# A change to a kernel

A Trainium2 kernel in raw Bass. Each change is traced through the code before it is run; then its result is given, and at the end why.

## The inputs

From the reference program:

~~~python
kernel_name = 'mk_cond_resid_d2_seqx_r4_108ae1'
~~~

The reference program's inputs, by name, type and shape:

~~~text
x: float32 [8, 256, 1024]
condB_coeff: float32 [8]
itok_B_6_15: int32 [8]
mask_Bx4096x4096_ik1: int32 [8, 1024, 1024]
L0_cond_W: float32 [1024, 1024]
L0_cond_b: float32 [1024]
L1_cond_base_weight: float32 [1024, 1024]
L1_cond_base_bias: float32 [1024]
L1_cond_lora_A_w: float32 [32, 16, 1024]
L1_cond_lora_B_w: float32 [32, 1024, 16]
~~~

## The kernel

This version passes the check below.

~~~python
from contextlib import ExitStack
import concourse.bass as bass
from concourse import mybir
F32 = mybir.dt.float32
F32R = mybir.dt.float32r
I32 = mybir.dt.int32
ALU = mybir.AluOpType
ACT = mybir.ActivationFunctionType
P = 128
Q = 32
HALF = 512
def two_layer_kernel(nc, x, coeff, ids, mask, W0, b0, W1, b1, lora_a, lora_b, out):
    NB, S, D = x.shape
    NL, R, _ = lora_a.shape
    KT = D // P
    TG = HALF // P
    ST = S // P
    NS = NB * KT
    MS = 4
    WS = 3
    W0S = 3
    W1S = 2
    assert (NB, S, D, R) == (8, 256, 1024, 16) and NB * R == P
    Z0, L1B, HB, TB = 0, 4, 6, (5, 7)
    units = [("w0", 0, 0, 0), ("w0", 0, 1, 1), ("x", 0, 0, 2), ("x", 1, 0, 3), ("x", 0, 1, 6), ("x", 1, 1, 7),
             ("w0", 1, 0, 0), ("w0", 1, 1, 1), ("w1", 0, 0, 2), ("w1", 0, 1, 3)]
    units += [("a", 0, h, TB[h]) for h in range(2)]
    for n in range(1, KT):
        if n + 1 < KT:
            units += [("w0", n + 1, h, TB[h]) for h in range(2)]
        if n == 4:
            units += [("b", 0, h, TB[h]) for h in range(2)]
        units += [("w1", n, h, TB[h]) for h in range(2)]
    number = {u[:3]: n for n, u in enumerate(units)}
    def copied(u):
        return sum(v[0] == "w0" for v in units[:u + 1])
    def parted(u):
        return sum(v[0] in ("w1", "a", "b") for v in units[:u + 1])
    def x_split(b, g):
        return 4 + 2 * (b - 1) + 2 - g
    def first_split(st, g):
        return 2 * g + st + 1
    def l1_bank(n):
        return L1B if n < KT else L1B + (n + 1) % 2
    with ExitStack() as ctx:
        def sb(name, shape, dt=F32):
            return ctx.enter_context(nc.sbuf_tensor(name, shape, dt))
        def sem(name):
            return ctx.enter_context(nc.semaphore(name))
        w0t = sb("w0t", [P, KT, KT, P])
        w1hi = sb("w1hi", [P, KT, D], F32R)
        w1lo = sb("w1lo", [P, KT, D], F32R)
        whi = sb("whi", [P, WS, KT, P], F32R)
        wlo = sb("wlo", [P, WS, KT, P], F32R)
        wm = sb("wm", [P, MS, D])
        xraw_at = nc.sbuf_base
        xraw = sb("xraw", [P, S // Q, S])
        xrows = nc.alloc_sbuf_tensor_at("xrows", [P, ST, D], F32, offset=xraw_at)
        xt = sb("xt", [P, TG, S])
        xhl_at = nc.sbuf_base
        xhl = sb("xhl", [P, 2, KT, 2 * S], F32R)
        w0raw = nc.alloc_sbuf_tensor_at("w0raw", [P, W0S, D], F32, offset=xhl_at + KT * 2 * S * 4)
        bsort = nc.alloc_sbuf_tensor_at("bsort", [P, KT, P], F32, offset=xhl_at + KT * 2 * S * 4 + W0S * D * 4)
        yhl = sb("yhl", [P, 2, 2 * S], F32R)
        ysum_at = nc.sbuf_base
        ysum = sb("ysum", [P, 2, S])
        b0row = nc.alloc_sbuf_tensor_at("b0row", [KT, P], F32, offset=ysum_at)
        zst_at = nc.sbuf_base
        zst = sb("zst", [P, 4, HALF])
        w1raw = nc.alloc_sbuf_tensor_at("w1raw", [P, W1S, KT, P], F32, offset=zst_at)
        abraw = sb("abraw", [P, D])
        bt = sb("bt", [P, D], F32R)
        ht = sb("ht", [P, S], F32R)
        at = sb("at", [P, KT, (NB + 3) * 2 * R], F32R)
        bhl_at = nc.sbuf_base
        bhl = sb("bhl", [P, 2, D], F32R)
        b1raw = nc.alloc_sbuf_tensor_at("b1raw", [1, D], F32, offset=bhl_at)
        b1lo = nc.alloc_sbuf_tensor_at("b1lo", [1, D], F32R, offset=bhl_at)
        b1hi = nc.alloc_sbuf_tensor_at("b1hi", [1, D], F32R, offset=bhl_at + D * 4)
        ident = sb("ident", [P, P])
        b0col = sb("b0col", [P, KT])
        cs = sb("cs", [P, NB])
        id_row = sb("id_row", [1, NB], I32)
        ps = ctx.enter_context(nc.psum_tensor("ps", [P, 8, HALF], F32))
        ids_in = sem("ids_in")
        coeff_in = sem("coeff_in")
        b0_in = sem("b0_in")
        b1_in = sem("b1_in")
        x_in = sem("x_in")
        rows_in = [sem(f"rows_in{st}") for st in range(ST)]
        mask_in = [sem(f"mask_in{s}") for s in range(MS)]
        w0_in = [sem(f"w0_in{c}") for c in range(KT)]
        w1_in = [sem(f"w1_in{s}") for s in range(W1S)]
        a_in = sem("a_in")
        b_in = sem("b_in")
        bias_moved = sem("bias_moved")
        bt_in = sem("bt_in")
        z_stored = [sem(f"z_stored{j}") for j in range(4)]
        ident_set = sem("ident_set")
        consts_set = sem("consts_set")
        w0_eyed = sem("w0_eyed")
        w1_eyed = sem("w1_eyed")
        b0_turned = sem("b0_turned")
        b0_moved = sem("b0_moved")
        b_sorted = sem("b_sorted")
        unit_turned = sem("unit_turned")
        w0_copied = sem("w0_copied")
        parts_hi = sem("parts_hi")
        parts_lo = sem("parts_lo")
        bias_hi = sem("bias_hi")
        bias_lo = sem("bias_lo")
        x_turned = sem("x_turned")
        x_hi = sem("x_hi")
        x_lo = sem("x_lo")
        sign_made = sem("sign_made")
        w_made = sem("w_made")
        w_hi = sem("w_hi")
        w_lo = sem("w_lo")
        l1_done = sem("l1_done")
        y_half = sem("y_half")
        y_made = sem("y_made")
        y_hi = sem("y_hi")
        y_lo = sem("y_lo")
        l2_done = sem("l2_done")
        h_done = sem("h_done")
        h_hi = sem("h_hi")
        h_lo = sem("h_lo")
        z_done = sem("z_done")
        z_moved_act = sem("z_moved_act")
        z_moved_dve = sem("z_moved_dve")
        block = ctx.enter_context(nc.Block())
        def part_views(u, part):
            kind, c, h, bank = units[u]
            src = ps[:, bank, :]
            if kind == "w1":
                return (w1hi, w1lo)[part][:, c, h * HALF:(h + 1) * HALF], src
            if kind == "a":
                dst = at[:, 4 * h:4 * h + 4, 0:2 * P].rearrange("p k (b two r) -> p k b two r", b=NB, two=2)
                return dst[:, :, :, part, :], src.rearrange("p (k b r) -> p k b r", k=4, b=NB)
            dst = bhl[:, part, :].rearrange("p (m o) -> p o m", o=KT)[:, 4 * h:4 * h + 4, :]
            return dst, src.rearrange("p (o m) -> p o m", o=4)
        @block.sync
        def _(sp):
            def load_mask(n):
                b, c = divmod(n, KT)
                s = n % MS
                if n >= MS:
                    sp.wait_ge(w_lo, n - MS + 1)
                src = mask[b].rearrange("(p k) o -> p k o", k=KT)[:, :, c * P:(c + 1) * P]
                dst = wm[:, s, :].bitcast(I32).rearrange("p (k o) -> p k o", k=KT)
                sp.dma_start(dst, src).then_inc(mask_in[s], 16)
            def load_x(b):
                if b == 1:
                    sp.wait_ge(unit_turned, number["x", 1, 1] + 1)
                else:
                    sp.wait_ge(x_turned, 2 * (b - 1))
                for a in range(4):
                    src = x[b, :, a * S:(a + 1) * S].rearrange("(n q) f -> q n f", q=Q)
                    sp.dma_start(xraw[a * Q:(a + 1) * Q, :, :], src).then_inc(x_in, 16)
            def load_w0(c):
                s = c % W0S
                if c >= W0S:
                    sp.wait_ge(unit_turned, number["w0", c - W0S, 1] + 1)
                sp.dma_start(w0raw[:, s, :], W0[c * P:(c + 1) * P, :]).then_inc(w0_in[c], 16)
            def load_w1(c):
                s = c % W1S
                if c >= W1S:
                    sp.wait_ge(unit_turned, number["w1", c - W1S, 1] + 1)
                src = W1.rearrange("(m p) k -> p m k", p=P)[:, :, c * P:(c + 1) * P]
                sp.dma_start(w1raw[:, s, :, :], src).then_inc(w1_in[s], 16)
            def move_bias():
                sp.wait_ge(consts_set, 1)
                sp.wait_ge(bias_hi, 1)
                sp.dma_start(bt[80:81, :].bitcast(F32), b1hi[:, :].bitcast(F32)).then_inc(bias_moved, 16)
                sp.wait_ge(bias_lo, 1)
                sp.dma_start(bt[81:82, :].bitcast(F32), b1lo[:, :].bitcast(F32)).then_inc(bias_moved, 16)
            def load_bt(b):
                if b == 0:
                    sp.wait_ge(parts_lo, parted(number["b", 0, 1]))
                else:
                    sp.wait_ge(z_done, 4 * b)
                rows = slice(b * R, (b + 1) * R)
                for r in range(0, 80, R):
                    sp.dma_start(bt[r:r + R, :].bitcast(F32), bhl[rows, 0, :].bitcast(F32)).then_inc(bt_in, 16)
                sp.dma_start(bt[96:96 + R, :].bitcast(F32), bhl[rows, 1, :].bitcast(F32)).then_inc(bt_in, 16)
            def store_z(b, st, oh):
                if oh == 0:
                    sp.wait_ge(z_moved_act, 2 * b + st + 1)
                else:
                    sp.wait_ge(z_moved_dve, 2 * b + st + 1)
                j = 2 * st + oh
                dst = out[b, st * P:(st + 1) * P, oh * HALF:(oh + 1) * HALF]
                sp.dma_start(dst, zst[:, j, :]).then_inc(z_stored[j], 16)
            load_w0(0)
            load_mask(0)
            for st in range(ST):
                sp.dma_start(xrows[:, st, :], x[0, st * P:(st + 1) * P, :]).then_inc(rows_in[st], 16)
            load_w0(1)
            load_mask(1)
            load_w1(0)
            load_w0(2)
            load_mask(2)
            load_w1(1)
            load_w0(3)
            load_mask(3)
            for n in range(NS):
                b, c = divmod(n, KT)
                if n + 4 < KT:
                    load_w0(n + 4)
                if n + 4 < NS:
                    load_mask(n + 4)
                if n + 2 < KT:
                    load_w1(n + 2)
                if n == 3:
                    move_bias()
                if n == 5:
                    load_bt(0)
                if c == 0 and b > 0:
                    for st in range(ST):
                        for oh in range(2):
                            store_z(b - 1, st, oh)
                    load_bt(b)
                if c == 3 and b + 1 < NB:
                    load_x(b + 1)
            for st in range(ST):
                for oh in range(2):
                    store_z(NB - 1, st, oh)
            for j in range(4):
                sp.wait_ge(z_stored[j], 16 * NB)
        @block.gpsimd
        def _(pool):
            def eye_w0(c):
                s = c % W0S
                pool.wait_ge(w0_in[c], 16)
                diag = w0raw[:, s, c * P:(c + 1) * P]
                nc.gpsimd.tensor_tensor(diag, diag, ident[:, :], ALU.add).then_inc(w0_eyed, 1)
            def eye_w1(c):
                s = c % W1S
                pool.wait_ge(w1_in[s], 16 * (c // W1S + 1))
                diag = w1raw[:, s, c, :]
                nc.gpsimd.tensor_tensor(diag, diag, ident[:, :], ALU.add).then_inc(w1_eyed, 1)
            def load_a(adapters):
                for e in adapters:
                    name = pool.value_load(id_row[0:1, e:e + 1], min_val=0, max_val=NL - 1)
                    src = lora_a[bass.ds(name, 1)].rearrange("e r d -> (e r) d")
                    pool.dma_start(abraw[e * R:(e + 1) * R, :], src).then_inc(a_in, 16)
            def load_b():
                pool.wait_ge(unit_turned, number["a", 0, 1] + 1)
                for e in range(NB):
                    name = pool.value_load(id_row[0:1, e:e + 1], min_val=0, max_val=NL - 1)
                    src = lora_b[bass.ds(name, 1)].rearrange("e (p o) r -> (e p) (o r)", p=P)
                    pool.dma_start(abraw[:, e * P:(e + 1) * P], src).then_inc(b_in, 16)
            def second_rows_lo(g):
                pool.wait_ge(x_hi, x_split(1, g))
                k = slice(g * TG, (g + 1) * TG)
                nc.gpsimd.tensor_tensor(xhl[:, 1, k, S:2 * S], xt[:, :, :], xhl[:, 1, k, 0:S].bitcast(F32),
                                        ALU.subtract).then_inc(x_lo, 1)
            nc.gpsimd.memset(ident[:, :], 0.0).then_inc(ident_set, 1)
            pool.wait_ge(ident_set, 1)
            nc.gpsimd.affine_select(out=ident[:, :], in_=ident[:, :], compare_op=ALU.not_equal, fill=1.0, base=0,
                                    pattern=[[-1, P]], channel_multiplier=1).then_inc(ident_set, 1)
            nc.gpsimd.memset(bt[:, :].bitcast(F32), 0.0).then_inc(consts_set, 1)
            nc.gpsimd.memset(ht[:, :].bitcast(F32), 1.0).then_inc(consts_set, 1)
            nc.gpsimd.memset(at[:, :, 2 * P:].bitcast(F32), 0.0).then_inc(consts_set, 1)
            pool.wait_ge(ident_set, 2)
            eye_w0(0)
            pool.wait_ge(ids_in, 16)
            load_a(range(0, 5))
            eye_w0(1)
            load_a(range(5, NB))
            eye_w1(0)
            eye_w0(2)
            eye_w1(1)
            eye_w0(3)
            eye_w0(4)
            eye_w1(2)
            pool.wait_ge(b1_in, 16)
            nc.gpsimd.tensor_copy(b1hi[:, :], b1raw[:, :]).then_inc(bias_hi, 1)
            pool.wait_ge(bias_hi, 1)
            nc.gpsimd.tensor_tensor(b1lo[:, :], b1raw[:, :], b1hi[:, :].bitcast(F32), ALU.subtract).then_inc(bias_lo, 1)
            eye_w0(5)
            eye_w1(3)
            load_b()
            eye_w0(6)
            eye_w1(4)
            pool.wait_ge(b_in, 16 * NB)
            nc.gpsimd.tensor_copy(bsort[:, :, :].rearrange("p o (b r) -> p o b r", b=NB),
                                  abraw[:, :].rearrange("p (b o r) -> p o b r", b=NB, o=KT)).then_inc(b_sorted, 1)
            eye_w0(7)
            eye_w1(5)
            eye_w1(6)
            second_rows_lo(1)
            eye_w1(7)
            second_rows_lo(0)
        @block.scalar
        def _(act):
            def copy_w0(c, h):
                u = number["w0", c, h]
                act.wait_ge(unit_turned, u + 1)
                nc.scalar.activation(w0t[:, c, 4 * h:4 * h + 4, :],
                                     ps[:, units[u][3], :].rearrange("p (t o) -> p t o", t=TG),
                                     ACT.Copy).then_inc(w0_copied, 1)
            def split_hi(kind, c, h):
                u = number[kind, c, h]
                act.wait_ge(unit_turned, u + 1)
                if kind == "b":
                    act.wait_ge(bias_moved, 32)
                dst, src = part_views(u, 0)
                nc.scalar.activation(dst, src, ACT.Copy).then_inc(parts_hi, 1)
            def sign(n):
                s = n % MS
                act.wait_ge(mask_in[s], 16 * (n // MS + 1))
                nc.scalar.activation(wm[:, s, :], wm[:, s, :].bitcast(I32), ACT.Copy,
                                     bias=-1.0, scale=2.0).then_inc(sign_made, 1)
            def chunk_hi(n):
                act.wait_ge(w_made, n + 1)
                if n >= WS:
                    act.wait_ge(l1_done, n - WS + 1)
                nc.scalar.activation(whi[:, n % WS, :, :], wm[:, n % MS, :].rearrange("p (k o) -> p k o", k=KT),
                                     ACT.Copy).then_inc(w_hi, 1)
            def rows_hi(b, g):
                act.wait_ge(x_turned, 2 * (b - 1) + 2 - g)
                if b == 1 and g == 1:
                    act.wait_ge(unit_turned, max(number["w0", 5, 1], number["b", 0, 1]) + 1)
                elif b == 1:
                    act.wait_ge(unit_turned, number["w0", KT - 1, 1] + 1)
                if b >= 2:
                    act.wait_ge(l1_done, KT * (b - 1))
                nc.scalar.activation(xhl[:, b % 2, g * TG:(g + 1) * TG, 0:S], xt[:, :, :], ACT.Copy).then_inc(x_hi, 1)
            def first_rows_hi(st, g):
                u = number["x", st, g]
                act.wait_ge(unit_turned, u + 1)
                nc.scalar.activation(xhl[:, 0, g * TG:(g + 1) * TG, st * P:(st + 1) * P],
                                     ps[:, units[u][3], :].rearrange("p (k m) -> p k m", k=TG),
                                     ACT.Copy).then_inc(x_hi, 1)
            def half_y(n):
                act.wait_ge(l1_done, n + 1)
                if n == 0:
                    act.wait_ge(b0_moved, 1)
                if n >= 2:
                    act.wait_ge(y_lo, n - 1)
                nc.scalar.activation(ysum[:, n % 2, :], ps[:, l1_bank(n), S:2 * S], ACT.Identity,
                                     bias=b0col[:, n % KT:n % KT + 1]).then_inc(y_half, 1)
            def y_parts_hi(n):
                act.wait_ge(y_made, n + 1)
                if n >= 2:
                    act.wait_ge(l2_done, n - 1)
                nc.scalar.activation(yhl[:, n % 2, 0:S], ysum[:, n % 2, :], ACT.Copy).then_inc(y_hi, 1)
            def h_parts_hi(b):
                act.wait_ge(h_done, b + 1)
                if b == 0:
                    act.wait_ge(consts_set, 3)
                else:
                    act.wait_ge(z_done, 4 * b)
                nc.scalar.activation(ht[0:2 * R, :], ps[0:2 * R, HB, 0:S], ACT.Copy).then_inc(h_hi, 1)
                nc.scalar.activation(ht[64:64 + R, :], ps[0:R, HB, S:2 * S], ACT.Copy).then_inc(h_hi, 1)
                act.wait_ge(h_hi, 3 * b + 1)
                nc.scalar.activation(ht[96:96 + R, :], ht[0:R, :].bitcast(F32), ACT.Copy).then_inc(h_hi, 1)
            def move_z(b, st):
                act.wait_ge(z_done, 4 * b + 2 * st + 1)
                if b > 0:
                    act.wait_ge(z_stored[2 * st], 16 * b)
                nc.scalar.activation(zst[:, 2 * st, :], ps[:, Z0 + 2 * st, :], ACT.Copy).then_inc(z_moved_act, 1)
            act.dma_start(cs[:, :], coeff.rearrange("(e b) -> e b", e=1).to_broadcast([P, NB])).then_inc(coeff_in, 16)
            act.dma_start(b0row[:, :], b0.rearrange("(c p) -> c p", p=P)).then_inc(b0_in, 16)
            act.dma_start(id_row[:, :], ids.rearrange("(e b) -> e b", e=1)).then_inc(ids_in, 16)
            act.dma_start(b1raw[:, :], b1.rearrange("(e o) -> e o", e=1)).then_inc(b1_in, 16)
            copy_w0(0, 0)
            copy_w0(0, 1)
            sign(0)
            chunk_hi(0)
            for g in range(2):
                for st in range(ST):
                    first_rows_hi(st, g)
            copy_w0(1, 0)
            sign(1)
            copy_w0(1, 1)
            half_y(0)
            chunk_hi(1)
            y_parts_hi(0)
            split_hi("w1", 0, 0)
            split_hi("w1", 0, 1)
            split_hi("a", 0, 0)
            split_hi("a", 0, 1)
            sign(2)
            for n in range(1, KT):
                if n + 1 < KT:
                    copy_w0(n + 1, 0)
                    copy_w0(n + 1, 1)
                if n == 4:
                    split_hi("b", 0, 0)
                    split_hi("b", 0, 1)
                half_y(n)
                chunk_hi(n + 1)
                y_parts_hi(n)
                split_hi("w1", n, 0)
                split_hi("w1", n, 1)
                if n >= 6:
                    rows_hi(1, 7 - n)
                sign(n + 2)
                if n == 7:
                    chunk_hi(9)
                    sign(10)
            for n in range(KT, NS):
                b, c = divmod(n, KT)
                if c in (5, 7) and b + 1 < NB:
                    rows_hi(b + 1, 1 - (c - 5) // 2)
                if n + 2 < NS:
                    chunk_hi(n + 2)
                half_y(n)
                if c == 0:
                    h_parts_hi(b - 1)
                elif n + 3 < NS:
                    sign(n + 3)
                y_parts_hi(n)
                if c == 0:
                    move_z(b - 1, 0)
                    move_z(b - 1, 1)
                    sign(n + 3)
            h_parts_hi(NB - 1)
            move_z(NB - 1, 0)
            move_z(NB - 1, 1)
        @block.vector
        def _(dve):
            def split_lo(kind, c, h):
                u = number[kind, c, h]
                dve.wait_ge(parts_hi, parted(u))
                hi, src = part_views(u, 0)
                lo, _ = part_views(u, 1)
                nc.vector.tensor_tensor(lo, src, hi.bitcast(F32), ALU.subtract).then_inc(parts_lo, 1)
            def turn_rows(b, g):
                dve.wait_ge(x_in, 64 * b)
                dve.wait_ge(x_lo, x_split(b, g) - 1)
                nc.vector.transpose(xt[:, :, :].rearrange("p t (n q) -> p n t q", q=Q),
                                    xraw[:, :, :].rearrange("p n (i k) -> p n k i", k=KT)[:, :, g * TG:(g + 1) * TG, :]).then_inc(x_turned, 1)
            def rows_lo(b, g):
                dve.wait_ge(x_hi, x_split(b, g))
                k = slice(g * TG, (g + 1) * TG)
                nc.vector.tensor_tensor(xhl[:, b % 2, k, S:2 * S], xt[:, :, :], xhl[:, b % 2, k, 0:S].bitcast(F32),
                                        ALU.subtract).then_inc(x_lo, 1)
            def first_rows_lo(st, g):
                u = number["x", st, g]
                dve.wait_ge(x_hi, first_split(st, g))
                k = slice(g * TG, (g + 1) * TG)
                nc.vector.tensor_tensor(xhl[:, 0, k, S + st * P:S + (st + 1) * P],
                                        ps[:, units[u][3], :].rearrange("p (k m) -> p k m", k=TG),
                                        xhl[:, 0, k, st * P:(st + 1) * P].bitcast(F32), ALU.subtract).then_inc(x_lo, 1)
            def make_w(n):
                b, c = divmod(n, KT)
                dve.wait_ge(sign_made, n + 1)
                if b == 0:
                    dve.wait_ge(w0_copied, 2 * (c + 1))
                chunk = wm[:, n % MS, :]
                nc.vector.scalar_tensor_tensor(chunk, chunk, cs[:, b:b + 1], w0t[:, c, :, :].rearrange("p k o -> p (k o)"),
                                               ALU.mult, ALU.add).then_inc(w_made, 1)
            def chunk_lo(n):
                dve.wait_ge(w_hi, n + 1)
                s = n % WS
                nc.vector.tensor_tensor(wlo[:, s, :, :], wm[:, n % MS, :].rearrange("p (k o) -> p k o", k=KT),
                                        whi[:, s, :, :].bitcast(F32), ALU.subtract).then_inc(w_lo, 1)
            def make_y(n):
                dve.wait_ge(y_half, n + 1)
                row = ysum[:, n % 2, :]
                nc.vector.tensor_tensor(row, ps[:, l1_bank(n), 0:S], row, ALU.add).then_inc(y_made, 1)
            def y_parts_lo(n):
                dve.wait_ge(y_hi, n + 1)
                nc.vector.tensor_tensor(yhl[:, n % 2, S:2 * S], ysum[:, n % 2, :], yhl[:, n % 2, 0:S].bitcast(F32),
                                        ALU.subtract).then_inc(y_lo, 1)
            def h_parts_lo(b):
                dve.wait_ge(h_hi, 3 * b + 2)
                nc.vector.tensor_tensor(ht[32:32 + 2 * R, :], ps[0:2 * R, HB, 0:S], ht[0:2 * R, :].bitcast(F32),
                                        ALU.subtract).then_inc(h_lo, 1)
            def move_z(b, st):
                dve.wait_ge(z_done, 4 * b + 2 * st + 2)
                if b > 0:
                    dve.wait_ge(z_stored[2 * st + 1], 16 * b)
                nc.vector.tensor_copy(zst[:, 2 * st + 1, :], ps[:, Z0 + 2 * st + 1, :]).then_inc(z_moved_dve, 1)
            dve.wait_ge(b0_turned, 1)
            nc.vector.tensor_copy(b0col[:, :], ps[:, L1B, 0:KT]).then_inc(b0_moved, 1)
            dve.wait_ge(coeff_in, 16)
            make_w(0)
            chunk_lo(0)
            for g in range(2):
                for st in range(ST):
                    first_rows_lo(st, g)
            make_w(1)
            make_y(0)
            chunk_lo(1)
            y_parts_lo(0)
            split_lo("w1", 0, 0)
            split_lo("w1", 0, 1)
            split_lo("a", 0, 0)
            split_lo("a", 0, 1)
            for n in range(1, KT):
                make_w(n + 1)
                if n == 4:
                    split_lo("b", 0, 0)
                    split_lo("b", 0, 1)
                make_y(n)
                chunk_lo(n + 1)
                y_parts_lo(n)
                split_lo("w1", n, 0)
                split_lo("w1", n, 1)
                if n in (5, 6):
                    turn_rows(1, 6 - n)
                if n == 7:
                    make_w(9)
                    chunk_lo(9)
            for n in range(KT, NS):
                b, c = divmod(n, KT)
                if n + 2 < NS:
                    make_w(n + 2)
                if c in (5, 7) and b + 1 < NB:
                    rows_lo(b + 1, 1 - (c - 5) // 2)
                if n + 2 < NS:
                    chunk_lo(n + 2)
                make_y(n)
                if c == 0:
                    h_parts_lo(b - 1)
                y_parts_lo(n)
                if c == 0:
                    move_z(b - 1, 0)
                    move_z(b - 1, 1)
                if c in (4, 6) and b + 1 < NB:
                    turn_rows(b + 1, 1 - (c - 4) // 2)
            h_parts_lo(NB - 1)
            move_z(NB - 1, 0)
            move_z(NB - 1, 1)
        @block.tensor
        def _(pe):
            def turn_unit(kind, c, h):
                u = number[kind, c, h]
                bank = units[u][3]
                before = [v for v in range(u) if units[v][3] == bank]
                if before and units[before[-1]][0] == "x":
                    pe.wait_ge(x_lo, first_split(*units[before[-1]][1:3]))
                elif before and units[before[-1]][0] == "w0":
                    pe.wait_ge(w0_copied, copied(before[-1]))
                elif before:
                    pe.wait_ge(parts_lo, parted(before[-1]))
                if kind == "w0":
                    pe.wait_ge(w0_eyed, c + 1)
                    raw = w0raw[:, c % W0S, :].rearrange("p (j k) -> p k j", k=KT)
                    cut = [raw[:, 4 * h + m, :] for m in range(4)]
                elif kind == "w1":
                    pe.wait_ge(w1_eyed, c + 1)
                    cut = [w1raw[:, c % W1S, 4 * h + m, :] for m in range(4)]
                elif kind == "x":
                    pe.wait_ge(rows_in[c], 16)
                    raw = xrows[:, c, :].rearrange("p (j k) -> p k j", k=KT)
                    cut = [raw[:, 4 * h + m, :] for m in range(4)]
                elif kind == "a":
                    pe.wait_ge(a_in, 16 * NB)
                    cut = [abraw[:, (4 * h + m) * P:(4 * h + m + 1) * P] for m in range(4)]
                else:
                    pe.wait_ge(b_sorted, 1)
                    cut = [bsort[:, 4 * h + m, :] for m in range(4)]
                for m in range(4):
                    op = nc.tensor.transpose(ps[:, bank, m * P:(m + 1) * P], cut[m], ident[:, :])
                op.then_inc(unit_turned, 1)
            def layer1(n, ks):
                b, c = divmod(n, KT)
                bank = l1_bank(n)
                s = n % WS
                if ks[0] == 0:
                    pe.wait_ge(w_lo, n + 1)
                    if n == 0:
                        pe.wait_ge(b0_moved, 1)
                    elif n < KT:
                        pe.wait_ge(y_made, n)
                    else:
                        pe.wait_ge(y_made, n - 1)
                    if n == KT:
                        pe.wait_ge(parts_lo, parted(number["w1", KT - 1, 0]))
                    if c == 0 and b > 0:
                        pe.wait_ge(x_lo, x_split(b, 0))
                for k in ks:
                    if n == 0 and k % TG == 0:
                        pe.wait_ge(x_lo, first_split(ST - 1, k // TG))
                    nc.tensor.matmul(ps[:, bank, :], whi[:, s, k, :], xhl[:, b % 2, k, :],
                                     start=(k == 0), stop=False, skip_group_check=True)
                    op = nc.tensor.matmul(ps[:, bank, 0:S], wlo[:, s, k, :], xhl[:, b % 2, k, 0:S],
                                          start=False, stop=(k == KT - 1), skip_group_check=True)
                if ks[-1] == KT - 1:
                    op.then_inc(l1_done, 1)
            def adapter_h(n):
                b, c = divmod(n, KT)
                pe.wait_ge(y_lo, n + 1)
                op = nc.tensor.matmul(ps[:, HB, :], at[:, c, b * 2 * R:b * 2 * R + P], yhl[:, n % 2, :],
                                      start=(c == 0), stop=(c == KT - 1))
                if c == KT - 1:
                    op.then_inc(h_done, 1)
            def layer2(n, st, oh):
                b, c = divmod(n, KT)
                j = 2 * st + oh
                if c == 0 and b > 0:
                    if oh == 0:
                        pe.wait_ge(z_moved_act, 2 * (b - 1) + st + 1)
                    else:
                        pe.wait_ge(z_moved_dve, 2 * (b - 1) + st + 1)
                hi = yhl[:, n % 2, st * P:(st + 1) * P]
                lo = yhl[:, n % 2, S + st * P:S + (st + 1) * P]
                cols = slice(oh * HALF, (oh + 1) * HALF)
                nc.tensor.matmul(ps[:, Z0 + j, :], hi, w1hi[:, c, cols], start=(c == 0), stop=False)
                nc.tensor.matmul(ps[:, Z0 + j, :], hi, w1lo[:, c, cols], start=False, stop=False)
                op = nc.tensor.matmul(ps[:, Z0 + j, :], lo, w1hi[:, c, cols], start=False, stop=False)
                if j == 3:
                    op.then_inc(l2_done, 1)
            def finish(b, st, oh):
                if st == 0 and oh == 0:
                    pe.wait_ge(h_hi, 3 * (b + 1))
                    pe.wait_ge(h_lo, b + 1)
                    pe.wait_ge(bt_in, 96 * (b + 1))
                    pe.wait_ge(bias_moved, 32)
                nc.tensor.matmul(ps[:, Z0 + 2 * st + oh, :], ht[:, st * P:(st + 1) * P],
                                 bt[:, oh * HALF:(oh + 1) * HALF], start=False, stop=True).then_inc(z_done, 1)
            pe.wait_ge(ident_set, 2)
            pe.wait_ge(b0_in, 16)
            nc.tensor.transpose(ps[:, L1B, 0:KT], b0row[:, :], ident[0:KT, 0:KT]).then_inc(b0_turned, 1)
            turn_unit("w0", 0, 0)
            turn_unit("w0", 0, 1)
            for g in range(2):
                for st in range(ST):
                    turn_unit("x", st, g)
            for n in range(NS + 1):
                b, c = divmod(n, KT)
                if n + 1 < KT:
                    layer1(n, range(0, 2))
                    turn_unit("w0", n + 1, 0)
                    layer1(n, range(2, 4))
                    turn_unit("w0", n + 1, 1)
                    if n == 4:
                        layer1(n, range(4, 6))
                        turn_unit("b", 0, 0)
                        layer1(n, range(6, 8))
                        turn_unit("b", 0, 1)
                    else:
                        layer1(n, range(4, 8))
                elif n < NS:
                    layer1(n, range(0, 8))
                if n == 0:
                    for h in range(2):
                        turn_unit("w1", 0, h)
                    for h in range(2):
                        turn_unit("a", 0, h)
                    continue
                m = n - 1
                if m == 0:
                    pe.wait_ge(consts_set, 3)
                    pe.wait_ge(w0_copied, copied(number["w0", 1, 1]))
                    pe.wait_ge(parts_lo, parted(number["a", 0, 1]))
                if m < KT:
                    pe.wait_ge(parts_lo, parted(number["w1", m, 1]))
                adapter_h(m)
                layer2(m, 0, 0)
                if 0 < n < KT:
                    turn_unit("w1", n, 0)
                layer2(m, 0, 1)
                layer2(m, 1, 0)
                if 0 < n < KT:
                    turn_unit("w1", n, 1)
                if m % KT == KT - 1:
                    finish(m // KT, 0, 0)
                    finish(m // KT, 0, 1)
                    finish(m // KT, 1, 0)
                layer2(m, 1, 1)
                if m % KT == KT - 1:
                    finish(m // KT, 1, 1)
_INS = ["x", "condB_coeff", "itok_B_6_15", "mask_Bx4096x4096_ik1", "L0_cond_W", "L0_cond_b",
        "L1_cond_base_weight", "L1_cond_base_bias", "L1_cond_lora_A_w", "L1_cond_lora_B_w"]
_OUTS = [((8, 256, 1024), "float32")]
def kernel(**inputs):
    import numpy as _np
    import concourse.bacc as _bacc
    from concourse import mybir as _mybir
    from concourse.bass_utils import run_bass_kernel_spmd as _run
    nc = _bacc.Bacc("TRN2", target_bir_lowering=False, num_devices=1, dynamic_dma_scratch_size=1024)
    arrays, args = {}, []
    for name in _INS:
        a = _np.ascontiguousarray(inputs[name])
        arrays[f"in_{name}_dram"] = a
        args.append(nc.dram_tensor(f"in_{name}_dram", a.shape, _mybir.dt.from_np(a.dtype), kind="ExternalInput").ap())
    for i, (shape, dtype) in enumerate(_OUTS):
        dt = _mybir.dt.from_np(_np.dtype(dtype))
        args.append(nc.dram_tensor(f"out_{i}_dram", shape, dt, kind="ExternalOutput").ap())
    two_layer_kernel(nc, *args)
    r = _run(nc, [arrays], core_ids=[0])
    got = tuple(r.results[0][f"out_{i}_dram"] for i in range(len(_OUTS)))
    return got[0]
~~~

## The check

Each version is built for the chip and then run in the instruction-level simulator with its race detector on. The run must end, and the outputs must be finite and agree with the reference within bounds. A version can fail by a data race, a semaphore race, a deadlock, NaN or inf, wrong values, a read of memory that it has not written, or a refusal by the build. The simulator fills memory that was never written with NaN and refuses most reads of bytes that still belong to an earlier tile. The race detector takes semaphore waits and drains, with what follows from them, as order. Queue order serves between TensorE's matmuls and transposes, except in the row-tile case below; on another engine it does not order a compute instruction's write after an earlier compute instruction's read, whatever the distance. It also counts as data races, when nothing orders them, two engines on one PSUM bank and 32-partition quadrant, reads included; two matmuls from different row tiles of one tiling mode into one bank and quadrant; and two Pool instructions in which different Q7 cores both read or both write the same 16 partitions, the cores being counted from each operand's start partition. A wait on an engine's compute instruction covers its earlier compute instructions. Most reads of SBUF or PSUM bytes last written under another tensor's name are refused, padding included.

## Change 1, to the kernel above

~~~diff
--- before.py
+++ after.py
@@ -24,13 +24,15 @@
     Z0, L1B, HB, TB = 0, 4, 6, (5, 7)
     units = [("w0", 0, 0, 0), ("w0", 0, 1, 1), ("x", 0, 0, 2), ("x", 1, 0, 3), ("x", 0, 1, 6), ("x", 1, 1, 7),
              ("w0", 1, 0, 0), ("w0", 1, 1, 1), ("w1", 0, 0, 2), ("w1", 0, 1, 3)]
-    units += [("a", 0, h, TB[h]) for h in range(2)]
     for n in range(1, KT):
         if n + 1 < KT:
             units += [("w0", n + 1, h, TB[h]) for h in range(2)]
         if n == 4:
             units += [("b", 0, h, TB[h]) for h in range(2)]
-        units += [("w1", n, h, TB[h]) for h in range(2)]
+        for h in range(2):
+            units.append(("w1", n, h, TB[h]))
+            if n == 1:
+                units.append(("a", 0, h, TB[h]))
     number = {u[:3]: n for n, u in enumerate(units)}
     def copied(u):
         return sum(v[0] == "w0" for v in units[:u + 1])
@@ -80,10 +82,13 @@
         ident = sb("ident", [P, P])
         b0col = sb("b0col", [P, KT])
         cs = sb("cs", [P, NB])
+        cs_twice = sb("cs_twice", [P, NB])
+        cs_minus = sb("cs_minus", [P, NB])
         id_row = sb("id_row", [1, NB], I32)
         ps = ctx.enter_context(nc.psum_tensor("ps", [P, 8, HALF], F32))
         ids_in = sem("ids_in")
         coeff_in = sem("coeff_in")
+        coeff_made = sem("coeff_made")
         b0_in = sem("b0_in")
         b1_in = sem("b1_in")
         x_in = sem("x_in")
@@ -112,7 +117,6 @@
         x_turned = sem("x_turned")
         x_hi = sem("x_hi")
         x_lo = sem("x_lo")
-        sign_made = sem("sign_made")
         w_made = sem("w_made")
         w_hi = sem("w_hi")
         w_lo = sem("w_lo")
@@ -211,7 +215,9 @@
                     load_mask(n + 4)
                 if n + 2 < KT:
                     load_w1(n + 2)
-                if n == 3:
+                if n == 1:
+                    load_x(1)
+                if n == 4:
                     move_bias()
                 if n == 5:
                     load_bt(0)
@@ -220,7 +226,7 @@
                         for oh in range(2):
                             store_z(b - 1, st, oh)
                     load_bt(b)
-                if c == 3 and b + 1 < NB:
+                if c == 3 and 0 < b < NB - 1:
                     load_x(b + 1)
             for st in range(ST):
                 for oh in range(2):
@@ -244,17 +250,12 @@
                     name = pool.value_load(id_row[0:1, e:e + 1], min_val=0, max_val=NL - 1)
                     src = lora_a[bass.ds(name, 1)].rearrange("e r d -> (e r) d")
                     pool.dma_start(abraw[e * R:(e + 1) * R, :], src).then_inc(a_in, 16)
-            def load_b():
+            def load_b(adapters):
                 pool.wait_ge(unit_turned, number["a", 0, 1] + 1)
-                for e in range(NB):
+                for e in adapters:
                     name = pool.value_load(id_row[0:1, e:e + 1], min_val=0, max_val=NL - 1)
                     src = lora_b[bass.ds(name, 1)].rearrange("e (p o) r -> (e p) (o r)", p=P)
                     pool.dma_start(abraw[:, e * P:(e + 1) * P], src).then_inc(b_in, 16)
-            def second_rows_lo(g):
-                pool.wait_ge(x_hi, x_split(1, g))
-                k = slice(g * TG, (g + 1) * TG)
-                nc.gpsimd.tensor_tensor(xhl[:, 1, k, S:2 * S], xt[:, :, :], xhl[:, 1, k, 0:S].bitcast(F32),
-                                        ALU.subtract).then_inc(x_lo, 1)
             nc.gpsimd.memset(ident[:, :], 0.0).then_inc(ident_set, 1)
             pool.wait_ge(ident_set, 1)
             nc.gpsimd.affine_select(out=ident[:, :], in_=ident[:, :], compare_op=ALU.not_equal, fill=1.0, base=0,
@@ -263,35 +264,35 @@
             nc.gpsimd.memset(ht[:, :].bitcast(F32), 1.0).then_inc(consts_set, 1)
             nc.gpsimd.memset(at[:, :, 2 * P:].bitcast(F32), 0.0).then_inc(consts_set, 1)
             pool.wait_ge(ident_set, 2)
+            pool.wait_ge(ids_in, 16)
+            load_a(range(0, 2))
             eye_w0(0)
-            pool.wait_ge(ids_in, 16)
-            load_a(range(0, 5))
+            load_a(range(2, 6))
             eye_w0(1)
-            load_a(range(5, NB))
+            load_a(range(6, NB))
             eye_w1(0)
             eye_w0(2)
             eye_w1(1)
             eye_w0(3)
+            load_b(range(0, 4))
             eye_w0(4)
             eye_w1(2)
+            load_b(range(4, NB))
+            eye_w0(5)
+            eye_w1(3)
+            pool.wait_ge(b_in, 16 * NB)
+            nc.gpsimd.tensor_copy(bsort[:, :, :].rearrange("p o (b r) -> p o b r", b=NB),
+                                  abraw[:, :].rearrange("p (b o r) -> p o b r", b=NB, o=KT)).then_inc(b_sorted, 1)
             pool.wait_ge(b1_in, 16)
             nc.gpsimd.tensor_copy(b1hi[:, :], b1raw[:, :]).then_inc(bias_hi, 1)
             pool.wait_ge(bias_hi, 1)
             nc.gpsimd.tensor_tensor(b1lo[:, :], b1raw[:, :], b1hi[:, :].bitcast(F32), ALU.subtract).then_inc(bias_lo, 1)
-            eye_w0(5)
-            eye_w1(3)
-            load_b()
             eye_w0(6)
             eye_w1(4)
-            pool.wait_ge(b_in, 16 * NB)
-            nc.gpsimd.tensor_copy(bsort[:, :, :].rearrange("p o (b r) -> p o b r", b=NB),
-                                  abraw[:, :].rearrange("p (b o r) -> p o b r", b=NB, o=KT)).then_inc(b_sorted, 1)
             eye_w0(7)
             eye_w1(5)
             eye_w1(6)
-            second_rows_lo(1)
             eye_w1(7)
-            second_rows_lo(0)
         @block.scalar
         def _(act):
             def copy_w0(c, h):
@@ -307,17 +308,15 @@
                     act.wait_ge(bias_moved, 32)
                 dst, src = part_views(u, 0)
                 nc.scalar.activation(dst, src, ACT.Copy).then_inc(parts_hi, 1)
-            def sign(n):
-                s = n % MS
-                act.wait_ge(mask_in[s], 16 * (n // MS + 1))
-                nc.scalar.activation(wm[:, s, :], wm[:, s, :].bitcast(I32), ACT.Copy,
-                                     bias=-1.0, scale=2.0).then_inc(sign_made, 1)
             def chunk_hi(n):
                 act.wait_ge(w_made, n + 1)
+                if n == 0:
+                    act.wait_ge(coeff_made, 2)
                 if n >= WS:
                     act.wait_ge(l1_done, n - WS + 1)
+                b = n // KT
                 nc.scalar.activation(whi[:, n % WS, :, :], wm[:, n % MS, :].rearrange("p (k o) -> p k o", k=KT),
-                                     ACT.Copy).then_inc(w_hi, 1)
+                                     ACT.Identity, bias=cs_minus[:, b:b + 1]).then_inc(w_hi, 1)
             def rows_hi(b, g):
                 act.wait_ge(x_turned, 2 * (b - 1) + 2 - g)
                 if b == 1 and g == 1:
@@ -367,22 +366,17 @@
             act.dma_start(b1raw[:, :], b1.rearrange("(e o) -> e o", e=1)).then_inc(b1_in, 16)
             copy_w0(0, 0)
             copy_w0(0, 1)
-            sign(0)
             chunk_hi(0)
             for g in range(2):
                 for st in range(ST):
                     first_rows_hi(st, g)
             copy_w0(1, 0)
-            sign(1)
             copy_w0(1, 1)
             half_y(0)
             chunk_hi(1)
             y_parts_hi(0)
             split_hi("w1", 0, 0)
             split_hi("w1", 0, 1)
-            split_hi("a", 0, 0)
-            split_hi("a", 0, 1)
-            sign(2)
             for n in range(1, KT):
                 if n + 1 < KT:
                     copy_w0(n + 1, 0)
@@ -390,17 +384,21 @@
                 if n == 4:
                     split_hi("b", 0, 0)
                     split_hi("b", 0, 1)
+                if n == 5:
+                    rows_hi(1, 1)
+                if n == 7:
+                    rows_hi(1, 0)
+                    chunk_hi(8)
                 half_y(n)
-                chunk_hi(n + 1)
+                if n < 7:
+                    chunk_hi(n + 1)
                 y_parts_hi(n)
-                split_hi("w1", n, 0)
-                split_hi("w1", n, 1)
-                if n >= 6:
-                    rows_hi(1, 7 - n)
-                sign(n + 2)
+                for h in range(2):
+                    split_hi("w1", n, h)
+                    if n == 1:
+                        split_hi("a", 0, h)
                 if n == 7:
                     chunk_hi(9)
-                    sign(10)
             for n in range(KT, NS):
                 b, c = divmod(n, KT)
                 if c in (5, 7) and b + 1 < NB:
@@ -410,13 +408,10 @@
                 half_y(n)
                 if c == 0:
                     h_parts_hi(b - 1)
-                elif n + 3 < NS:
-                    sign(n + 3)
                 y_parts_hi(n)
                 if c == 0:
                     move_z(b - 1, 0)
                     move_z(b - 1, 1)
-                    sign(n + 3)
             h_parts_hi(NB - 1)
             move_z(NB - 1, 0)
             move_z(NB - 1, 1)
@@ -447,17 +442,19 @@
                                         xhl[:, 0, k, st * P:(st + 1) * P].bitcast(F32), ALU.subtract).then_inc(x_lo, 1)
             def make_w(n):
                 b, c = divmod(n, KT)
-                dve.wait_ge(sign_made, n + 1)
+                dve.wait_ge(mask_in[n % MS], 16 * (n // MS + 1))
                 if b == 0:
                     dve.wait_ge(w0_copied, 2 * (c + 1))
                 chunk = wm[:, n % MS, :]
-                nc.vector.scalar_tensor_tensor(chunk, chunk, cs[:, b:b + 1], w0t[:, c, :, :].rearrange("p k o -> p (k o)"),
+                nc.vector.scalar_tensor_tensor(chunk, chunk.bitcast(I32), cs_twice[:, b:b + 1], w0t[:, c, :, :].rearrange("p k o -> p (k o)"),
                                                ALU.mult, ALU.add).then_inc(w_made, 1)
             def chunk_lo(n):
                 dve.wait_ge(w_hi, n + 1)
                 s = n % WS
-                nc.vector.tensor_tensor(wlo[:, s, :, :], wm[:, n % MS, :].rearrange("p (k o) -> p k o", k=KT),
-                                        whi[:, s, :, :].bitcast(F32), ALU.subtract).then_inc(w_lo, 1)
+                b = n // KT
+                nc.vector.scalar_tensor_tensor(wlo[:, s, :, :], wm[:, n % MS, :].rearrange("p (k o) -> p k o", k=KT),
+                                               cs_minus[:, b:b + 1], whi[:, s, :, :].bitcast(F32),
+                                               ALU.add, ALU.subtract).then_inc(w_lo, 1)
             def make_y(n):
                 dve.wait_ge(y_half, n + 1)
                 row = ysum[:, n % 2, :]
@@ -478,6 +475,9 @@
             dve.wait_ge(b0_turned, 1)
             nc.vector.tensor_copy(b0col[:, :], ps[:, L1B, 0:KT]).then_inc(b0_moved, 1)
             dve.wait_ge(coeff_in, 16)
+            nc.vector.tensor_scalar(cs_twice[:, :], cs[:, :], 2.0, None, ALU.mult).then_inc(coeff_made, 1)
+            nc.vector.tensor_scalar(cs_minus[:, :], cs[:, :], -1.0, None, ALU.mult).then_inc(coeff_made, 1)
+            dve.wait_ge(coeff_made, 2)
             make_w(0)
             chunk_lo(0)
             for g in range(2):
@@ -489,20 +489,26 @@
             y_parts_lo(0)
             split_lo("w1", 0, 0)
             split_lo("w1", 0, 1)
-            split_lo("a", 0, 0)
-            split_lo("a", 0, 1)
             for n in range(1, KT):
                 make_w(n + 1)
                 if n == 4:
                     split_lo("b", 0, 0)
                     split_lo("b", 0, 1)
+                if n == 7:
+                    rows_lo(1, 0)
+                    chunk_lo(8)
                 make_y(n)
-                chunk_lo(n + 1)
+                if n < 7:
+                    chunk_lo(n + 1)
                 y_parts_lo(n)
-                split_lo("w1", n, 0)
-                split_lo("w1", n, 1)
-                if n in (5, 6):
-                    turn_rows(1, 6 - n)
+                if n == 5:
+                    rows_lo(1, 1)
+                for h in range(2):
+                    split_lo("w1", n, h)
+                    if n == 1:
+                        split_lo("a", 0, h)
+                if n in (3, 6):
+                    turn_rows(1, 2 - n // 3)
                 if n == 7:
                     make_w(9)
                     chunk_lo(9)
@@ -588,6 +594,8 @@
                 pe.wait_ge(y_lo, n + 1)
                 op = nc.tensor.matmul(ps[:, HB, :], at[:, c, b * 2 * R:b * 2 * R + P], yhl[:, n % 2, :],
                                       start=(c == 0), stop=(c == KT - 1))
+                if n == 0:
+                    op.then_inc(l2_done, 1)
                 if c == KT - 1:
                     op.then_inc(h_done, 1)
             def layer2(n, st, oh):
@@ -604,7 +612,7 @@
                 nc.tensor.matmul(ps[:, Z0 + j, :], hi, w1hi[:, c, cols], start=(c == 0), stop=False)
                 nc.tensor.matmul(ps[:, Z0 + j, :], hi, w1lo[:, c, cols], start=False, stop=False)
                 op = nc.tensor.matmul(ps[:, Z0 + j, :], lo, w1hi[:, c, cols], start=False, stop=False)
-                if j == 3:
+                if j == 3 and n > 0:
                     op.then_inc(l2_done, 1)
             def finish(b, st, oh):
                 if st == 0 and oh == 0:
@@ -629,6 +637,9 @@
                     turn_unit("w0", n + 1, 0)
                     layer1(n, range(2, 4))
                     turn_unit("w0", n + 1, 1)
+                    if n == 2:
+                        pe.wait_ge(parts_lo, parted(number["a", 0, 1]))
+                        adapter_h(0)
                     if n == 4:
                         layer1(n, range(4, 6))
                         turn_unit("b", 0, 0)
@@ -641,14 +652,22 @@
                 if n == 0:
                     for h in range(2):
                         turn_unit("w1", 0, h)
-                    for h in range(2):
-                        turn_unit("a", 0, h)
                     continue
                 m = n - 1
                 if m == 0:
                     pe.wait_ge(consts_set, 3)
                     pe.wait_ge(w0_copied, copied(number["w0", 1, 1]))
-                    pe.wait_ge(parts_lo, parted(number["a", 0, 1]))
+                    pe.wait_ge(parts_lo, parted(number["w1", 0, 1]))
+                    pe.wait_ge(y_lo, 1)
+                    layer2(0, 0, 0)
+                    turn_unit("w1", 1, 0)
+                    layer2(0, 0, 1)
+                    turn_unit("a", 0, 0)
+                    layer2(0, 1, 0)
+                    turn_unit("w1", 1, 1)
+                    turn_unit("a", 0, 1)
+                    layer2(0, 1, 1)
+                    continue
                 if m < KT:
                     pe.wait_ge(parts_lo, parted(number["w1", m, 1]))
                 adapter_h(m)
~~~

### Trace

1. The hunks in order.
- `units`: the two "a" units leave the position after ("w1",0,1) and follow ("w1",1,h), in banks 5 and 7.
- SBUF: `cs_twice` and `cs_minus`, [P, 8] each. Semaphores: `coeff_made` added, `sign_made` removed.
- sync: `load_x(1)` moves to n == 1, `move_bias()` from n == 3 to n == 4; later `load_x` calls keep c == 3 for b = 1..6.
- gpsimd: `load_a` and `load_b` split into ranges, `second_rows_lo` removed, bias parts placed after `bsort`.
- scalar: `sign` removed, `chunk_hi` takes bias `cs_minus`; `rows_hi(1, .)`, the "a" splits and `chunk_hi(8)` move.
- vector: `make_w` reads I32 and `cs_twice`; `chunk_lo` becomes scalar_tensor_tensor; `rows_lo(1, .)`, `turn_rows(1, .)` and the "a" splits move.
- tensor: `adapter_h(0)` moves into `layer1(2)` and carries the first `l2_done`; the m == 0 block is rewritten.

2. Unit numbers, by hand: w0 0: 0,1; x: 2..5; w0 1: 6,7; w1 0: 8,9; w0 2: 10,11; w1 1 0: 12; a 0: 13; w1 1 1: 14; a 1: 15; w0 3: 16,17; w1 2: 18,19; w0 4: 20,21; w1 3: 22,23; w0 5: 24,25; b: 26,27; w1 4: 28,29; w0 6: 30,31; w1 5: 32,33; w0 7: 34,35; w1 6: 36,37; w1 7: 38,39. PE at n = 1 turns w0 2 inside `layer1(1)`, then `turn_unit("w1", 1, 0)`, a 0, w1 1 1, a 1. This is the list order, so `unit_turned` counts agree. ACT and DVE split w1 1 0, a 0, w1 1 1, a 1, so `parted` agrees.

3. Does the reuse of bank 5 block at n = 1? a 0 waits `parts_lo` for parted(12) = 3. ACT needs `half_y(1)` (l1_done 2, available), `chunk_hi(2)` (w_made 3, from w0 2 already turned) and `y_parts_hi(1)`; DVE follows with the same items. None waits on a 0. Closed.

4. Space, in bytes per partition: w0t, w1hi, w1lo 98304; whi, wlo 24576; wm 16384; xraw 8192; xt 4096; xhl 32768; yhl 4096; ysum 2048; zst 8192; abraw 4096; bt 4096; ht 1024; at 11264; bhl 8192; ident 512; that is 227840. b0col, cs, id_row add 96, the new pair 64: 228000. Active 229376 less the 1024 of `dynamic_dma_scratch_size` is 228352. It fits.

5. Coefficients. The DVE writes `cs_twice` and `cs_minus` after `coeff_in`, then waits `coeff_made` 2; ACT waits 2 before `chunk_hi(0)`. 2·c·mask + W, then −c, equals c(2·mask − 1) + W. `make_w` waits directly on `mask_in[n % MS]` at 16(n//4 + 1). The slot is reloaded after `w_lo`, which follows both reads. The new operands are SBUF, one [P,1] fp32 scalar each, all starting at partition 0; an integer stream is converted by the engine, per the Trainium skill's VectorE page. Closed.

6. yhl slot 0: `y_parts_hi(2)` waits `l2_done` 1. That increment is now on `adapter_h(0)`, issued after every `layer2(0, ...)`; matmuls complete in program order by the Trainium skill's TensorE page, so both readers are covered. Layer2(1) gives 2, as `y_parts_hi(3)` expects. `adapter_h(0)` itself waits parts_lo parted(15) = 6, which ACT and DVE reach in their n = 1 trip, before `y_parts_hi(2)`. Closed.

7. xraw: `load_x(1)` waits `unit_turned` 6, which is x 1 1 turned, so xrows is no longer read. DVE `turn_rows(1, 1)` comes at n = 3 and needs x_lo 4; `turn_rows(1, 0)` at n = 6 needs x_lo 5, given by `rows_lo(1, 1)` at n = 5. `rows_hi(1, 1)` covers bytes 8K to 16K of xhl slot 1 (w0raw slot 2 and bsort) and waits unit 28, past w0 5 and b. `rows_hi(1, 0)` waits 36, past w0 7. `chunk_hi(8)` and `chunk_lo(8)` keep matching order at n = 7. Closed.

8. Pool: `load_b(range(0, 4))` waits `unit_turned` 16. The raws needed for it, w0 2 and w1 1, are eyed earlier in the queue. The copy that raises b_sorted itself waits only on the b loads. The bias parts then need `b1_in`. No wait here looks forward, so `bias_hi` and `bias_lo` do arrive.

9. The sync queue at n = 4 runs, in this order: `load_mask(8)` (w_lo 5), then `if n + 2 < KT: load_w1(n + 2)`, that is `load_w1(6)`, then `move_bias()`. `load_w1(6)` first executes `sp.wait_ge(unit_turned, number["w1", c - W1S, 1] + 1)` = number["w1",4,1] + 1 = 30. Can unit 29 be turned before the bias has moved?

10. PE at n = 4 turns b 0 within `layer1(4)` and b 1 right after it (units 26, 27), reaching count 28. After `adapter_h(3)` and `layer2(3, 0, 0)` comes `turn_unit("w1", 4, 0)`, unit 28, bank 5. The last earlier unit in bank 5 is 26, kind "b", so the final branch runs: `pe.wait_ge(parts_lo, parted(26))`. The counted units are 8, 9, 12, 13, 14, 15, 18, 19, 22, 23, 26: 11.

11. The eleventh `parts_lo` is `split_lo("b", 0, 0)`, which waits `parts_hi` 11, which is `split_hi("b", 0, 0)` on ACT. That function has `if kind == "b": act.wait_ge(bias_moved, 32)`. Both increments of `bias_moved` come only from `move_bias()`, sitting behind `load_w1(6)` on the sync queue.

12. The cycle: SP waits `unit_turned` 30 at count 28; PE waits `parts_lo` 11 at 10; DVE waits `parts_hi` 11 at 10; ACT waits `bias_moved` 32 at 0; SP holds the increments. Could another queue break it? Pool issues no `bias_moved` DMA and turns no unit. In the earlier version `move_bias()` followed `load_w1(5)` at n = 3, whose wait is for w1 3 1, turned before any wait on b; that is why it passed.

13. Does the load position matter, for instance could `load_w1(6)` be skipped? 4 + 2 = 6 < 8 and 6 ≥ W1S, so both the call and its wait occur. The cycle does not depend on timing.

14. Anything met earlier? Steps 2 to 8 leave counts, aliases and operands in order through trip n = 3, and no unordered pair was found. The forecast is a hang in trip n = 4: SP blocks at `load_w1(6)` ahead of `move_bias()`, on every schedule. The early `adapter_h(0)` and moved xt work stay sound, but the run does not end.

Verdict before the run: it deadlocks (chance of passing: 2 in 100).

### Result

The version deadlocked.

~~~text
DeadlockException: Deadlock detected!
simulate(): machine quiescent with 15 timeline(s) still parked — deadlock:
  Core 0: ACT waits for SP, SP waits for PE, PE waits for DVE, DVE waits for ACT.
  Core 0: ACT is stuck at I-747 (Activation, kernel.py:310): bias_moved (Sem124) is 0 and must be >= 32. SP I-108 (DMACopy, kernel.py:178) would add 16, but comes 2 instructions after I-105, where SP is stuck; 1 more inst
~~~

## Trying a fix

Steps 9 to 12 found this: ACT at `bias_moved` 0 of 32 is `split_hi("b", 0, 0)`, and the message parks SP at I-105, two instructions before I-108, which adds 16. `move_bias()` must precede `load_w1(6)`; reordering trip 4 does that and keeps its later trip.

~~~diff
--- before.py
+++ after.py
@@ -214,10 +214,10 @@
                 if n + 4 < NS:
                     load_mask(n + 4)
+                if n == 4:
+                    move_bias()
                 if n + 2 < KT:
                     load_w1(n + 2)
                 if n == 1:
                     load_x(1)
-                if n == 4:
-                    move_bias()
                 if n == 5:
                     load_bt(0)
~~~

Before `move_bias()` SP now waits at n == 4 only for `w_lo` 5, which DVE gives in trip 3. Pool's bias parts need `eye_w0(5)`, `eye_w1(3)` and the b loads, whose raws SP loads by n == 1, so no new cycle forms. No count or space total changes. The remaining risk is a race in the moved `xt` or `adapter_h(0)` work that the hang hid; the waits for both appear sufficient. Chance of passing: 89 in 100.

The patched version passed the check.

The run confirms that the order in trip 4 made the cycle, and the check found no second fault behind it; the patched version was not run on a chip. It cures the hang with no added wait and keeps `move_bias()` in trip n == 4. `load_w1(6)` now issues behind the two bias DMAs, as it did in the kernel before the change. Restoring `if n == 3:` is another place by the code, untried on its own.

## Why change 1 failed

The deciding rule comes from the code: one queue takes its waits in order, so an increment behind a wait does not issue until that wait is met. The result confirms it. In the kernel before the change, `if n == 3:` put `move_bias()` after `load_w1(5)`, whose wait, for ("w1", 3, 1), needs no "b" split. A chip would hang too, on every schedule.

The trace in hindsight. The forecast was right, by the true cause. Steps 9 to 12 decided it and hold on a recount: unit 29 behind the wait in `load_w1(6)`, and the eleventh `parts_lo` behind bank 5. The first result bears out step 4, since the version built and ran; for step 8 it shows only that Pool is not in the printed cycle. The patched version keeps the edits of steps 5 to 8 and passed, so the bias parts do arrive and the checker accepts the early `adapter_h(0)` and the moved `x` work; for a chip that settles nothing. No step rested on left-out lines.

To carry over. When an instruction that raises a semaphore is moved later on an in-order queue, or a wait is put ahead of it, list each wait that newly stands ahead of it, and follow each through the other engines to see whether it needs that instruction's own increment. Here bank reuse in PSUM carried the dependency.
